# Zeroing of the bucket accumulators moved from a GpSimd memset to a broadcast DMA on the sync queue, and a deeper ring for the sorting one-hots

A Trainium2 kernel in raw Bass, reviewed for correctness before it was run.

## The reference

~~~python
import numpy as np
import jax
import jax.numpy as jnp
def _softmax(x, axis=-1):
    return jax.nn.softmax(x, axis=axis)
def _gelu(x):
    return jax.nn.gelu(x, approximate=True)
def _silu(x):
    return jax.nn.silu(x)
def _sigmoid(x):
    return jax.nn.sigmoid(x)
def _layernorm(x, axis=-1, eps=1e-05):
    m = jnp.mean(x, axis=axis, keepdims=True)
    v = jnp.var(x, axis=axis, keepdims=True)
    return (x - m) / jnp.sqrt(v + eps)
def _scatter_add(tgt, idx, src, axis=0):
    return tgt.at[idx].add(src)
def _segment_sum(src, seg, n):
    return jax.ops.segment_sum(src, seg, n)
kernel_name = 'mk_gnn_ffn_d1_gnn_r8_db278a'
def setup_inputs(seed: int=0):
    np.random.seed(seed)
    _w = jnp.asarray
    def _rec_inputs():
        import jax
        import jax.numpy as jnp
        _gk = jax.random.key(seed)
        x = -0.0006008 + 1.001 * jax.random.normal(jax.random.fold_in(_gk, 1), (1250, 512), jnp.float32)
        _s = jax.random.randint(jax.random.fold_in(_gk, 2), (20000,), 0, 1250, jnp.int32)
        _d = jax.random.randint(jax.random.fold_in(_gk, 3), (20000,), 0, 1250, jnp.int32)
        _loop = jnp.arange(1250, dtype=jnp.int32)
        src = jnp.concatenate([_s, _d, _loop])
        dst = jnp.concatenate([_d, _s, _loop])
        _o = jnp.argsort(dst, stable=True)
        src = src[_o]
        dst = dst[_o]
        edge_attr_20 = jax.random.uniform(jax.random.fold_in(_gk, 12), (41250, 20), jnp.float32, 0.0, 0.999999)
        edge_attr_3 = -0.0005747 + 0.998114 * jax.random.normal(jax.random.fold_in(_gk, 13), (41250, 3), jnp.float32)
        edge_weight = jax.random.uniform(jax.random.fold_in(_gk, 14), (41250,), jnp.float32, 0.0, 0.999973)
        return (x, src, dst, edge_attr_20, edge_attr_3, edge_weight)
    x, src, dst, edge_attr_20, edge_attr_3, edge_weight = _rec_inputs()
    def _L0_gnn_setup():
        import jax, jax.numpy as jnp
        import numpy as np
        N_ATOMS = 625
        N_EDGES = 6250
        C = 128
        F = 128
        N_RBF = 20
        LOG2 = float(np.log(2.0))
        Y0 = float(1.0 / np.sqrt(4.0 * np.pi))
        Y1_SCALE = float(np.sqrt(3.0 / (4.0 * np.pi)))
        def shifted_softplus(x):
            return jax.nn.softplus(x) - LOG2
        def _forward(x, idx_i, idx_j, f_ij, rcut_ij, r_ij, W_in2f_s, W_in2f_v, Wf1, bf1, Wf2, bf2, W1_s, W1_v, W2_s, W2_v):
            n = x.shape[0]
            e = r_ij.shape[0]
            xs = x[:, :C] @ (W_in2f_s / np.sqrt(C))
            xv = jnp.einsum('nci,cf->nfi', x[:, C:].reshape(n, C, 3), W_in2f_v) / np.sqrt(C)
            sj = xs[idx_j]
            vj = xv[idx_j]
            u = r_ij / jnp.linalg.norm(r_ij, axis=-1, keepdims=True)
            Yv = Y1_SCALE * u
            o0a = sj * Y0
            o0b = jnp.einsum('efi,ei->ef', vj, Yv) / np.sqrt(3.0)
            s2 = jnp.stack([o0a, o0b], axis=-1).reshape(e, 2 * F)
            ova = sj[:, :, None] * Yv[:, None, :]
            ovb = vj * Y0
            v2 = jnp.stack([ova, ovb], axis=2)
            w1 = jnp.cross(vj, Yv[:, None, :]) / np.sqrt(2.0)
            ax, ay, az = (vj[..., 0], vj[..., 1], vj[..., 2])
            bx, by, bz = (Yv[:, None, 0], Yv[:, None, 1], Yv[:, None, 2])
            t = jnp.stack([(ax * by + ay * bx) / np.sqrt(2.0), (ay * bz + az * by) / np.sqrt(2.0), (2.0 * az * bz - ax * bx - ay * by) / np.sqrt(6.0), (az * bx + ax * bz) / np.sqrt(2.0), (ax * bx - ay * by) / np.sqrt(2.0)], axis=-1)
            h = shifted_softplus(f_ij @ Wf1 + bf1)
            W = (h @ Wf2 + bf2) * rcut_ij[:, None]
            m_s = s2 * W[:, :2 * F]
            m_v = (v2.reshape(e, 2 * F, 3) * W[:, 2 * F:4 * F, None]).reshape(e, 6 * F)
            m_w = (w1 * W[:, 4 * F:5 * F, None]).reshape(e, 3 * F)
            m_t = (t * W[:, 5 * F:6 * F, None]).reshape(e, 5 * F)
            x_ij = jnp.concatenate([m_s, m_v, m_w, m_t], axis=1)
            agg = jax.ops.segment_sum(x_ij, idx_i, num_segments=n)
            S = agg[:, :2 * F] @ (W1_s / np.sqrt(2 * F))
            V = jnp.einsum('nmi,mc->nci', agg[:, 2 * F:8 * F].reshape(n, 2 * F, 3), W1_v) / np.sqrt(2 * F)
            S = shifted_softplus(S)
            S = S @ (W2_s / np.sqrt(C))
            V = jnp.einsum('nci,cd->ndi', V, W2_v) / np.sqrt(C)
            return jnp.concatenate([S, V.reshape(n, 3 * C)], axis=1)
        key = jax.random.key(seed)
        ks = jax.random.split(key, 16)
        f32 = jnp.float32
        x = jax.random.normal(ks[0], (N_ATOMS, 4 * C), f32)
        idx_i = jnp.sort(jax.random.randint(ks[1], (N_EDGES,), 0, N_ATOMS))
        idx_j = jax.random.randint(ks[2], (N_EDGES,), 0, N_ATOMS)
        f_ij = jax.random.uniform(ks[3], (N_EDGES, N_RBF), f32)
        rcut_ij = jax.random.uniform(ks[4], (N_EDGES,), f32)
        r_ij = jax.random.normal(ks[5], (N_EDGES, 3), f32)
        W_in2f_s = jax.random.normal(ks[6], (C, F), f32)
        W_in2f_v = jax.random.normal(ks[7], (C, F), f32)
        Wf1 = jax.random.normal(ks[8], (N_RBF, F), f32) / np.sqrt(N_RBF)
        bf1 = 0.1 * jax.random.normal(ks[9], (F,), f32)
        Wf2 = jax.random.normal(ks[10], (F, 6 * F), f32) / np.sqrt(F)
        bf2 = 0.1 * jax.random.normal(ks[11], (6 * F,), f32)
        W1_s = jax.random.normal(ks[12], (2 * F, C), f32)
        W1_v = jax.random.normal(ks[13], (2 * F, C), f32)
        W2_s = jax.random.normal(ks[14], (C, C), f32)
        W2_v = jax.random.normal(ks[15], (C, C), f32)
        return dict(x=x, idx_i=idx_i, idx_j=idx_j, f_ij=f_ij, rcut_ij=rcut_ij, r_ij=r_ij, W_in2f_s=W_in2f_s, W_in2f_v=W_in2f_v, Wf1=Wf1, bf1=bf1, Wf2=Wf2, bf2=bf2, W1_s=W1_s, W1_v=W1_v, W2_s=W2_s, W2_v=W2_v)
    _L0_gnn_all = _L0_gnn_setup()
    _L0_gnn_in = {k: v for k, v in _L0_gnn_all.items() if k in ('W_in2f_s', 'W_in2f_v', 'Wf1', 'bf1', 'Wf2', 'bf2', 'W1_s', 'W1_v', 'W2_s', 'W2_v')}
    del _L0_gnn_all
    def _L0_ffn_setup():
        import jax, jax.numpy as jnp
        import numpy as np
        B, L, H, E, F, C = (8, 1024, 512, 8, 1024, 2)
        key = jax.random.key(seed)
        ks = jax.random.split(key, 4)
        x = jax.random.normal(ks[0], (B, L, H), jnp.float32)
        Wg = jax.random.normal(ks[1], (H, E), jnp.float32) * H ** (-0.5)
        W1 = jax.random.normal(ks[2], (E, H, F), jnp.float32) * H ** (-0.5)
        b1 = jnp.zeros((E, F), jnp.float32)
        W2 = jax.random.normal(ks[3], (E, F, H), jnp.float32) * F ** (-0.5)
        b2 = jnp.zeros((E, H), jnp.float32)
        return {'x': x, 'Wg': Wg, 'W1': W1, 'b1': b1, 'W2': W2, 'b2': b2}
    _L0_ffn_all = _L0_ffn_setup()
    _L0_ffn_in = {k: v for k, v in _L0_ffn_all.items() if k in ('Wg', 'W1', 'b1', 'W2', 'b2')}
    del _L0_ffn_all
    return {'x': x, 'src': src, 'dst': dst, 'edge_attr_20': edge_attr_20, 'edge_attr_3': edge_attr_3, 'edge_weight': edge_weight, 'L0_gnn_W_in2f_s': _L0_gnn_in['W_in2f_s'], 'L0_gnn_W_in2f_v': _L0_gnn_in['W_in2f_v'], 'L0_gnn_Wf1': _L0_gnn_in['Wf1'], 'L0_gnn_bf1': _L0_gnn_in['bf1'], 'L0_gnn_Wf2': _L0_gnn_in['Wf2'], 'L0_gnn_bf2': _L0_gnn_in['bf2'], 'L0_gnn_W1_s': _L0_gnn_in['W1_s'], 'L0_gnn_W1_v': _L0_gnn_in['W1_v'], 'L0_gnn_W2_s': _L0_gnn_in['W2_s'], 'L0_gnn_W2_v': _L0_gnn_in['W2_v'], 'L0_ffn_Wg': _L0_ffn_in['Wg'], 'L0_ffn_W1': _L0_ffn_in['W1'], 'L0_ffn_b1': _L0_ffn_in['b1'], 'L0_ffn_W2': _L0_ffn_in['W2'], 'L0_ffn_b2': _L0_ffn_in['b2']}
def reference(x, src, dst, edge_attr_20, edge_attr_3, edge_weight, L0_gnn_W_in2f_s, L0_gnn_W_in2f_v, L0_gnn_Wf1, L0_gnn_bf1, L0_gnn_Wf2, L0_gnn_bf2, L0_gnn_W1_s, L0_gnn_W1_v, L0_gnn_W2_s, L0_gnn_W2_v, L0_ffn_Wg, L0_ffn_W1, L0_ffn_b1, L0_ffn_W2, L0_ffn_b2):
    import jax
    import jax.numpy as jnp
    def _L0_gnn_ref(x, idx_i, idx_j, f_ij, rcut_ij, r_ij, W_in2f_s, W_in2f_v, Wf1, bf1, Wf2, bf2, W1_s, W1_v, W2_s, W2_v):
        import jax, jax.numpy as jnp
        import numpy as np
        N_ATOMS = 625
        N_EDGES = 6250
        C = 128
        F = 128
        N_RBF = 20
        LOG2 = float(np.log(2.0))
        Y0 = float(1.0 / np.sqrt(4.0 * np.pi))
        Y1_SCALE = float(np.sqrt(3.0 / (4.0 * np.pi)))
        def shifted_softplus(x):
            return jax.nn.softplus(x) - LOG2
        def _forward(x, idx_i, idx_j, f_ij, rcut_ij, r_ij, W_in2f_s, W_in2f_v, Wf1, bf1, Wf2, bf2, W1_s, W1_v, W2_s, W2_v):
            n = x.shape[0]
            e = r_ij.shape[0]
            xs = x[:, :C] @ (W_in2f_s / np.sqrt(C))
            xv = jnp.einsum('nci,cf->nfi', x[:, C:].reshape(n, C, 3), W_in2f_v) / np.sqrt(C)
            sj = xs[idx_j]
            vj = xv[idx_j]
            u = r_ij / jnp.linalg.norm(r_ij, axis=-1, keepdims=True)
            Yv = Y1_SCALE * u
            o0a = sj * Y0
            o0b = jnp.einsum('efi,ei->ef', vj, Yv) / np.sqrt(3.0)
            s2 = jnp.stack([o0a, o0b], axis=-1).reshape(e, 2 * F)
            ova = sj[:, :, None] * Yv[:, None, :]
            ovb = vj * Y0
            v2 = jnp.stack([ova, ovb], axis=2)
            w1 = jnp.cross(vj, Yv[:, None, :]) / np.sqrt(2.0)
            ax, ay, az = (vj[..., 0], vj[..., 1], vj[..., 2])
            bx, by, bz = (Yv[:, None, 0], Yv[:, None, 1], Yv[:, None, 2])
            t = jnp.stack([(ax * by + ay * bx) / np.sqrt(2.0), (ay * bz + az * by) / np.sqrt(2.0), (2.0 * az * bz - ax * bx - ay * by) / np.sqrt(6.0), (az * bx + ax * bz) / np.sqrt(2.0), (ax * bx - ay * by) / np.sqrt(2.0)], axis=-1)
            h = shifted_softplus(f_ij @ Wf1 + bf1)
            W = (h @ Wf2 + bf2) * rcut_ij[:, None]
            m_s = s2 * W[:, :2 * F]
            m_v = (v2.reshape(e, 2 * F, 3) * W[:, 2 * F:4 * F, None]).reshape(e, 6 * F)
            m_w = (w1 * W[:, 4 * F:5 * F, None]).reshape(e, 3 * F)
            m_t = (t * W[:, 5 * F:6 * F, None]).reshape(e, 5 * F)
            x_ij = jnp.concatenate([m_s, m_v, m_w, m_t], axis=1)
            agg = jax.ops.segment_sum(x_ij, idx_i, num_segments=n)
            S = agg[:, :2 * F] @ (W1_s / np.sqrt(2 * F))
            V = jnp.einsum('nmi,mc->nci', agg[:, 2 * F:8 * F].reshape(n, 2 * F, 3), W1_v) / np.sqrt(2 * F)
            S = shifted_softplus(S)
            S = S @ (W2_s / np.sqrt(C))
            V = jnp.einsum('nci,cd->ndi', V, W2_v) / np.sqrt(C)
            return jnp.concatenate([S, V.reshape(n, 3 * C)], axis=1)
        return _forward(x, idx_i, idx_j, f_ij, rcut_ij, r_ij, W_in2f_s, W_in2f_v, Wf1, bf1, Wf2, bf2, W1_s, W1_v, W2_s, W2_v)
    def _L0_ffn_ref(x, Wg, W1, b1, W2, b2):
        import jax, jax.numpy as jnp
        import numpy as np
        B, L, H, E, F, C = (8, 1024, 512, 8, 1024, 2)
        b, l, h = x.shape
        e = Wg.shape[1]
        k = min(max(int(l * C / e), 1), l)
        S = jax.nn.softmax(x @ Wg, axis=-1)
        St = jnp.swapaxes(S, 1, 2)
        G, I = jax.lax.top_k(St, k)
        ex = jnp.take_along_axis(x[:, None], I[..., None], axis=2)
        hmid = jax.nn.gelu(jnp.einsum('bekh,ehf->bekf', ex, W1) + b1[None, :, None, :], approximate=False)
        out = jnp.einsum('bekf,efh->bekh', hmid, W2) + b2[None, :, None, :]
        vals = G[..., None] * out
        new_x = jnp.zeros_like(x).at[jnp.arange(b)[:, None, None], I].add(vals)
        return new_x
    x = x + _L0_gnn_ref(_layernorm(x, axis=-1), src, dst, edge_attr_20, edge_weight, edge_attr_3, L0_gnn_W_in2f_s, L0_gnn_W_in2f_v, L0_gnn_Wf1, L0_gnn_bf1, L0_gnn_Wf2, L0_gnn_bf2, L0_gnn_W1_s, L0_gnn_W1_v, L0_gnn_W2_s, L0_gnn_W2_v)
    x = x + _L0_ffn_ref(_layernorm(x, axis=-1)[None], L0_ffn_Wg, L0_ffn_W1, L0_ffn_b1, L0_ffn_W2, L0_ffn_b2)[0]
    return x
_drawn_inputs = setup_inputs
def setup_inputs(seed=0):
    import zlib
    import numpy as np
    out = dict(_drawn_inputs(seed))
    spreads = {'L0_ffn_b1': (0.0, 0.286), 'L0_ffn_b2': (0.0, 0.1)}
    factors = {}
    for name, (base, spread) in spreads.items():
        noise = np.random.default_rng([zlib.crc32(name.encode()), seed]).standard_normal(out[name].shape)
        drawn = base * np.exp(spread * noise) if base else spread * noise
        out[name] = jnp.asarray(drawn.astype(out[name].dtype))
    for name, factor in factors.items():
        out[name] = (out[name] * factor).astype(out[name].dtype)
    return out
~~~

## The kernel before

This version passed the check below.

Parts that the change does not touch are left out, as marked.

~~~python
import math
from contextlib import ExitStack
import numpy as np
import concourse.bass as bass
from concourse import mybir
from concourse.alu_op_type import AluOpType as ALU
F32 = mybir.dt.float32
I32 = mybir.dt.int32
BF16 = mybir.dt.bfloat16
F16 = mybir.dt.float16
ACT = mybir.ActivationFunctionType
AX = mybir.AxisListType
P = 128
NODES, HID, FDIM, EDGES, RBF = 1250, 512, 128, 41250, 20
BLOCKS = 10
BP = NODES // BLOCKS
BUCKETS = 20
WIDE = 64
NCOLS = -(-EDGES // P)
PADDED = NCOLS * P
TAIL = -(-(PADDED - EDGES) // P)
PLANES = 5
QUAD = 4
TILES = -(-((EDGES + BUCKETS * (P - 1)) // P) // QUAD) * QUAD
QUADS = TILES // QUAD
TCOLS = -(-TILES // P)
OH_RING = 16
BESIDE = 12
POSITIVE = -(-NCOLS // 2)
LEAST = 46
FRACTION = 7
SIGN = 256
FAR = 4
def column(n):
    return n // 2 + POSITIVE * (n % 2)
RING = 3
GRING = 6
PRING = 4
SRING = 2
BODIES = QUADS // RING
REC = 32
PARTS = 4
R_W, R_VEC, R_LOCAL, R_DST = 20, 21, 24, 25
MAGIC = 12582912.0
INVALID = 64.0
EPS = 1e-5
LOG2 = math.log(2.0)
Y0 = 1.0 / math.sqrt(4.0 * math.pi)
Y1 = math.sqrt(3.0 / (4.0 * math.pi))
EXPERTS, FFN = 8, 1024
CAP = max(NODES * 2 // EXPERTS, 1)
RCH = 3
RP = CAP // RCH
HK, FK = HID // P, FFN // P
SEARCH, UNROLL = 15, 5
TOK = 6
W_A, W_Q, W_D, W_B = range(4)
P_A, P_D, P_Q, P_B, PRODS = 0, 1, 4, 5, 8
SUM_A, SUM_D0, SUM_C0, SUM_B = 0, 1, 4, 7
SUMS = 8 * BP
# ... lines 61 to 74 left out
def build(nc, x, src, rec_in, w_s, w_v, wf1, bf1, wf2, bf2, w1s, w1v, w2s, w2v,
          wg, wu, bu, wd, bd, out):
    ctx = ExitStack()
    with ctx:
        def sb(name, shape, dtype=F32):
            return ctx.enter_context(nc.sbuf_tensor(name, shape, dtype))
        def sem(name):
            return ctx.enter_context(nc.semaphore(name))
        table_d = nc.dram_tensor("table_d", [NODES, HID], F32, kind="Internal").ap()
        rec_d = nc.dram_tensor("rec_d", [1 + PADDED, REC], F32, kind="Internal").ap()
        xn_d = nc.dram_tensor("xn_d", [NODES, HID], F32, kind="Internal").ap()
        region_u = sb("region_u", [P, NCOLS * REC])
        region_r = sb("region_r", [P, 2 * HK * FFN])
        region_s = sb("region_s", [P, 2 * BLOCKS * HID])
        region_x = sb("region_x", [P, BLOCKS * HID])
        unsorted = region_u[:, :].rearrange("p (j r) -> p j r", r=REC)
        x_sb = region_s[:, 0:BLOCKS * HID].rearrange("p (t h) -> p t h", t=BLOCKS)
        tab_sb = region_s[:, BLOCKS * HID:2 * BLOCKS * HID].rearrange("p (t h) -> p t h", t=BLOCKS)
        sums = region_s[:, 0:BUCKETS * HID]
        sums_t = region_u[:, 0:BLOCKS * SUMS]
        x1 = region_x[0:BP, :].rearrange("p (t h) -> p t h", t=BLOCKS)
        def by_bucket(flat):
            return flat.rearrange("p (b j) -> p b j", b=BUCKETS)
        masks = region_x[:, 0:BUCKETS * NCOLS // 2].bitcast(BF16)
        at_planes = BUCKETS * NCOLS // 2
        planes = region_x[:, at_planes:at_planes + PLANES * NCOLS].rearrange("p (k j) -> p k j", k=PLANES)
        squares = region_x[:, 0:4 * NCOLS].rearrange("p (k j) -> p k j", k=4)
        target, local, bucket, bad, place = (planes[:, k, :] for k in range(PLANES))
        scan = region_r[:, 0:BUCKETS * NCOLS]
        at_slots = OH_RING * TILES // 2
        at_far = at_slots + OH_RING * P // 2
        tile_oh = region_r[:, 0:at_slots].bitcast(BF16).rearrange("p (g t) -> p g t", g=OH_RING)
        slot_oh = region_r[:, at_slots:at_far].bitcast(BF16).rearrange("p (g s) -> p g s", g=OH_RING)
        far = region_r[:, at_far:at_far + FAR * P // 2].bitcast(BF16).rearrange("p (g s) -> p g s", g=FAR)
        gath = sb("gath", [P, GRING, HID])
        prod = sb("prod", [P, PRING, PRODS, FDIM])
        oneh = sb("oneh", [P, PRING, 4, WIDE])
# ... lines 112 to 114 left out
        soft = sb("soft", [P, 2, QUAD * P])
        c_rep = sb("c_rep", [P, 4 * FDIM])
        h_flat = h_t[:, :, :].rearrange("p a b -> p (a b)")
        src_i = soft[:, 0, 0:NCOLS].bitcast(I32)
# ... lines 119 to 122 left out
        cnt, before, total, off, ends, tiles, upto, base, row_at = (
            h_flat[:, k * BUCKETS:(k + 1) * BUCKETS] for k in range(9))
        at_map = 9 * BUCKETS
        bucket_le = h_flat[:, at_map:at_map + TCOLS * BUCKETS].rearrange("p (k b) -> p k b", k=TCOLS)
        ident = sb("ident", [P, P])
        lower = sb("lower", [P, P])
# ... lines 129 to 154 left out
        PS = ctx.enter_context(nc.psum_tensor("PS", [P, 8, 512], F32))
        ps_w = [PS[:, bank, :] for bank in (2, 3, 5, 6)]
        ps_h = PS[:, 4, :]
        ps_t = PS[:, 7, 0:P]
        ps_c = PS[:, 5, 0:2 * BUCKETS]
        ps_inv = PS[:, 1, 0:TILES]
        ps_d = PS[:, 7, :]
# ... lines 162 to 168 left out
        pe_passed = sem("pe_passed")
        s_null = sem("s_null")
        s_vec = sem("s_vec")
        s_recd = sem("s_recd")
# ... lines 173 to 179 left out
        s_tabe = sem("s_tabe")
        s_table = sem("s_table")
        s_wready = sem("s_wready")
        s_cps = sem("s_cps")
# ... lines 184 to 192 left out
        s_mapped = sem("s_mapped")
        s_zero = sem("s_zero")
        recs_in = [sem(f"recs_in{r}") for r in range(RING)]
        rows_in = [sem(f"rows_in{g}") for g in range(GRING)]
# ... lines 197 to 258 left out
        GROUP = 4
        xn_t = [at[:, 0:HK * GROUP * BP].rearrange("p (k n) -> p k n", k=HK) for at in (prod_f, gath_f[:, 2 * 4 * BP:])]
        logits_t = region_s[0:EXPERTS, BLOCKS * HID:BLOCKS * HID + NODES]
        bu_raw = sb("bu_raw", [EXPERTS * FK, P])
        bu_col = sb("bu_col", [P, EXPERTS * FK])
        xn = region_s[0:BP, 0:BLOCKS * HID].rearrange("p (t h) -> p t h", t=BLOCKS)
        up_w = [r[:, 0:HK * FFN].rearrange("p (k f) -> p k f", k=HK) for r in (region_u, region_r)]
        dn_w = [r[:, HK * FFN:2 * HK * FFN].rearrange("p (k h) -> p k h", k=FK) for r in (region_u, region_r)]
# ... lines 267 to 269 left out
        rank_oh = region_s[0:BP, at_oh:at_oh + BLOCKS * CAP // 2].bitcast(BF16).rearrange("p (t r) -> p t r", t=BLOCKS)
        ex_rows = region_x[0:RP, 0:2 * RCH * HID].rearrange("p (a c h) -> p a c h", a=2, c=RCH)
        bd_sb = region_x[0:RP, 2 * RCH * HID:2 * RCH * HID + 2 * HID].rearrange("p (a h) -> p a h", a=2)
        y_sb = gath_f[0:RP, :].rearrange("p (a c h) -> p a c h", a=2, c=RCH)
        GE = BLOCKS * EXPERTS
# ... lines 275 to 294 left out
            k = HK // PARTS
            rows = wu[bass.ds(e, 1), part * k * P:(part + 1) * k * P, :].rearrange("a (k p) f -> p (a k) f", p=P)
            sp.dma_start(up_w[slot][:, part * k:(part + 1) * k, :], rows).then_inc(w_up[slot], 16)
        def load_down(sp, e, slot, part):
            k = FK // PARTS
            rows = wd[bass.ds(e, 1), part * k * P:(part + 1) * k * P, :].rearrange("a (k p) h -> p (a k) h", p=P)
            sp.dma_start(dn_w[slot][:, part * k:(part + 1) * k, :], rows).then_inc(w_dn[slot], 16)
        with nc.Block() as block:
            @block.sync
            def _(sp):
                sp.dma_start(src_i, src).then_inc(s_src, 16)
                sp.dma_start(unsorted, rec_in).then_inc(s_edges, 16)
                sp.dma_start(x_sb[0:BP], x.rearrange("(p t) h -> p t h", t=BLOCKS)).then_inc(s_x, 16)
                sp.wait_ge(s_wready, 1)
                for to, of in ((w_in[:, 0, :], w_s), (w_in[:, 1, :], w_v),
                               *((wf1_sb[k * REC:k * REC + RBF, k, :], wf1) for k in range(QUAD)),
                               (wf2_raw, wf2[:, 0:4 * FDIM]),
                               (bf2_raw, bf2.rearrange("(a n) -> a n", a=1)[:, 0:4 * FDIM].to_broadcast(
                                   [96, 4 * FDIM])),
                               (b1col[:, 0:1], bf1.rearrange("(p a) -> p a", a=1)),
                               (w1_sb[:, 0], w1s.rearrange("(f k) c -> f k c", k=2)),
                               (w1_sb[:, 1], w1v.rearrange("(f k) c -> f k c", k=2)),
                               (w2_sb[:, 0, :], w2s), (w2_sb[:, 1, :], w2v),
                               (wg_sb[:, :, :], wg.rearrange("(k p) e -> p k e", p=P))):
                    sp.dma_start(to, of).then_inc(s_small, 16)
                sp.wait_ge(s_null, 1)
                sp.dma_start(rec_d[0:1, :], null[0:1, :]).then_inc(s_recd, 16)
                sp.wait_ge(s_vec, 1)
                sp.dma_start(rec_d[1:1 + PADDED].rearrange("(p j) r -> p j r", p=P), unsorted).then_inc(s_recd, 16)
                for t in range(0, BLOCKS, 2):
                    sp.wait_ge(s_tabe, t + 2)
                    sp.dma_start(table_d.rearrange("(p t) h -> p t h", t=BLOCKS)[:, t:t + 2, :],
                                 tab_sb[0:BP, t:t + 2, :]).then_inc(s_table, 16)
                sp.dma_start(bu_raw[:, :], bu.rearrange("e (k f) -> (e k) f", f=P)).then_inc(s_bu, 16)
                for t in range(0, BLOCKS, 2):
                    sp.wait_ge(prod_ready, 8 * QUAD + 2 * QUAD * t)
                    sp.dma_start(x1[:, t:t + 2, :], x.rearrange("(p t) h -> p t h", t=BLOCKS)[:, t:t + 2, :]
                                 ).then_inc(s_x1, 16)
                for part in range(2 * PARTS):
                    sp.wait_ge(prod_ready, (32 + 3 * part) * QUAD)
                    (load_up, load_down)[part // PARTS](sp, 1, 1, part % PARTS)
            @block.gpsimd
            def _(pool):
                link = Chain(pool, s_pool)
                nc.gpsimd.iota(iota_i[:, :], pattern=[[1, TILES]], base=0, channel_multiplier=0).then_inc(s_const, 1)
                for at, n, base_ in ((0, POSITIVE, LEAST), (POSITIVE, NCOLS - POSITIVE, SIGN + LEAST),
                                     (NCOLS, POSITIVE, SIGN + LEAST)):
                    nc.gpsimd.iota(name_i[:, at:at + n], pattern=[[1 << FRACTION, n]], base=base_ << FRACTION,
                                   channel_multiplier=1).then_inc(s_const, 1)
                nc.gpsimd.iota(tile_i[:, :], pattern=[[P, TCOLS]], base=0, channel_multiplier=1).then_inc(s_const, 1)
                link(nc.gpsimd.memset(lower[:, :], 1.0))
                nc.gpsimd.affine_select(out=lower[:, :], in_=lower[:, :], compare_op=ALU.is_gt, fill=0.0,
                                        base=0, pattern=[[1, P]], channel_multiplier=-1).then_inc(s_const, 1)
                nc.gpsimd.memset(ones[:, :], 1.0).then_inc(s_const, 1)
                nc.gpsimd.memset(null[:, :], 0.0).then_inc(s_null, 1)
                link(nc.gpsimd.memset(ident[:, :], 0.0))
                nc.gpsimd.affine_select(out=ident[:, :], in_=ident[:, :], compare_op=ALU.not_equal, fill=1.0,
                                        base=0, pattern=[[-1, P]], channel_multiplier=1).then_inc(s_const, 1)
                pool.wait_ge(s_table, 16 * (BLOCKS // 2))
                nc.gpsimd.memset(sums, 0.0).then_inc(s_zero, 1)
                def gather_record(t):
                    q, k = t // QUAD, t % QUAD
                    if q >= RING:
                        hold(pool, prod_ready, t - RING * QUAD + 1, pool_passed)
                        pool.wait_ge(ohy_ready, t - RING * QUAD + 1)
                    nc.gpsimd.indirect_dma_start(
                        out=recs[:, q % RING, k, :], out_offset=None, in_=rec_d,
                        in_offset=bass.IndirectOffsetOnAxis(ap=inv_i[:, t:t + 1], axis=0),
                        bounds_check=PADDED, oob_is_err=False).then_inc(recs_in[q % RING], 16)
                def gather_source(t):
                    q, k = t // QUAD, t % QUAD
                    if k == 0:
                        hold(pool, recs_in[q % RING], 16 * QUAD * (q // RING + 1), pool_passed)
                    if t >= GRING:
                        hold(pool, prod_ready, t - GRING + 1, pool_passed)
                    nc.gpsimd.indirect_dma_start(
                        out=gath[:, t % GRING, :], out_offset=None, in_=table_d,
                        in_offset=bass.IndirectOffsetOnAxis(
                            ap=recs[:, q % RING, k, R_DST:R_DST + 1].bitcast(I32), axis=0),
                        bounds_check=NODES - 1, oob_is_err=False).then_inc(rows_in[t % GRING], 16)
                pool.wait_ge(s_recd, 32)
                hold(pool, i_ready, 1, pool_passed)
                pool.wait_ge(s_wready, 2)
                for t in range(GRING):
                    gather_record(t)
                for t in range(TILES):
                    if t + GRING < TILES:
                        gather_record(t + GRING)
                    gather_source(t)
            @block.scalar
            def _(act):
                def evacuate_x(t):
                    act.wait_ge(s_xt, t + 1)
# ... lines 388 to 398 left out
                    nc.scalar.activation(far[:, m % FAR, :], iota_h[:, 0:P], ACT.Abs, bias=bucket[:, j:j + 1],
                                         scale=-1.0).then_inc(i_far, 1)
                def slot_one_hot(m):
                    n = 2 * m
                    j = column(n)
                    act.wait_ge(i_far, m + 1)
                    if n >= OH_RING:
                        act.wait_ge(i_done, n - OH_RING + 1)
                    nc.scalar.activation(slot_oh[:, n % OH_RING, :], far[:, m % FAR, :], ACT.Relu, bias=name[:, j:j + 1],
                                         scale=minus_name[:, j:j + 1]).then_inc(i_slot, 1)
                def slot_columns(first, last):
                    turns = range(first // 2, -(-last // 2))
                    for m in turns:
                        distance(m)
                        if m > turns[0]:
                            slot_one_hot(m - 1)
                    slot_one_hot(turns[-1])
                act.wait_ge(s_sq, 1)
                nc.scalar.activation(squares[:, 0, :], squares[:, 3, :], ACT.Sqrt).then_inc(s_rt, 1)
                act.wait_ge(s_sq, 2)
                nc.scalar.activation(rstd[0:BP, 1, :], rstd[0:BP, 0, :], ACT.Sqrt).then_inc(s_rt, 1)
                evacuate_x(0)
                evacuate_x(1)
                for t in range(BLOCKS):
                    evacuate_table(t)
                    if t + 2 < BLOCKS:
                        evacuate_x(t + 2)
                    slot_columns(BESIDE * t, BESIDE * (t + 1))
                slot_columns(BESIDE * BLOCKS, NCOLS)
                nc.scalar.preload_act_table_set("natural_log_exp_and_others")
                act.wait_ge(s_wready, 2)
                act.sem_inc(rec_t_ready, 1)
                act.wait_ge(s_cps, 3)
                nc.scalar.copy(c_rep[:, :], ps_d).then_inc(s_cps, 1)
                def evacuate_records(q, r):
                    act.wait_ge(t_done, q + 1)
                    nc.scalar.copy(rec_t[:, r, :], ps_t).then_inc(rec_t_ready, 1)
                def size_of_z(q):
                    act.wait_ge(m1_done, q + 1)
                    nc.scalar.activation(soft[:, 0, :], ps_h, ACT.Abs, bias=b1col[:, 0:1]).then_inc(soft_chain, 1)
                def exp_of_z(q):
                    act.wait_ge(soft_chain, 2 * q + 1)
                    nc.scalar.activation(soft[:, 0, :], soft[:, 0, :], ACT.Exp, scale=-1.0).then_inc(soft_chain, 1)
                def log_of_z(q, first=False):
                    act.wait_ge(soft_chain, 2 * q + 2)
                    if not first:
                        act.wait_ge(h_ready, q)
                    nc.scalar.activation(soft[:, 1, :], soft[:, 0, :], ACT.Ln, bias=1.0).then_inc(ln_ready, 1)
                def scaled_one_hots(t, r, k, slot):
                    act.wait_ge(oh_ready, t + 1)
                    for i in range(3):
                        last = nc.scalar.activation(oneh[:, slot, 1 + i, :], oneh[:, slot, 0, :], ACT.Copy,
                                                    scale=recs[:, r, k, R_VEC + i:R_VEC + i + 1])
                    last.then_inc(ohy_ready, 1)
                def seed(t, slot):
                    act.wait_ge(prod_ready, t - PRING + 1)
                    nc.scalar.copy(ps_w[slot], c_rep[:, :]).then_inc(seeded, 1)
                def step(q, r, ahead=True):
                    nxt, t = (r + 1) % RING, QUAD * q + QUAD
                    if not ahead:
                        return
                    evacuate_records(q + 1, nxt)
                    seed(t, 0)
                    seed(t + 1, 1)
                    size_of_z(q + 1)
                    exp_of_z(q + 1)
                    seed(t + 2, 2)
# ... lines 466 to 483 left out
            def _(dve):
# ... lines 485 to 496 left out
                def count_edges():
                    link(nc.vector.tensor_copy(target, src_i))
                    rounded(local, target, 1.0 / BUCKETS, -0.475)
                    link(nc.vector.scalar_tensor_tensor(out=bucket, in0=local, scalar=-float(BUCKETS), in1=target,
                                                        op0=ALU.mult, op1=ALU.add))
                    link(nc.vector.tensor_scalar(bad[:, tail], target[:, tail], NODES - 0.5, INVALID, ALU.is_ge, ALU.mult))
                    link(nc.vector.tensor_tensor(bucket[:, tail], bucket[:, tail], bad[:, tail], ALU.add))
                    for b in range(BUCKETS):
                        link.add(nc.vector.tensor_scalar(by_bucket(masks)[:, b, :], bucket, float(b), None, ALU.is_equal))
                    link.wait()
                    link(nc.vector.tensor_tensor_scan(scan, masks, masks, 0.0, ALU.add, ALU.bypass))
                    link(nc.vector.tensor_copy(ends, by_bucket(scan)[:, :, NCOLS - 1]))
                    link.add(nc.vector.tensor_copy(cnt[:, 0:1], ends[:, 0:1]))
                    link.add(nc.vector.tensor_tensor(cnt[:, 1:], ends[:, 1:], ends[:, :-1], ALU.subtract))
                    link.wait()
                    dve.sem_inc(s_tot, 1)
                def place_buckets():
                    dve.wait_ge(s_base, 1)
                    link(nc.vector.tensor_copy(h_flat[:, BUCKETS:3 * BUCKETS], ps_c))
                    rounded(tiles, total, 1.0 / P, 0.498)
                    link(nc.vector.tensor_tensor_scan(upto, tiles, tiles, 0.0, ALU.add, ALU.bypass))
# ... lines 518 to 522 left out
                def place_edges():
                    at = by_bucket(scan)
                    for b in range(BUCKETS):
                        link.add(nc.vector.scalar_tensor_tensor(out=at[:, b, :], in0=at[:, b, :], scalar=off[:, b:b + 1],
                                                                in1=by_bucket(masks)[:, b, :], op0=ALU.add, op1=ALU.mult))
                    link.wait()
                    for to, of in ((slice(0, 10), slice(10, 20)), (slice(0, 5), slice(5, 10)),
# ... lines 530 to 548 left out
                def directions():
                    dve.wait_ge(s_rt, 1)
                    vec = unsorted[:, :, R_VEC:R_VEC + 3]
                    newton_rsqrt(squares[:, 1, :], squares[:, 3, :], squares[:, 0, :], squares[:, 2, :])
                    link(nc.vector.tensor_tensor(vec, vec, squares[:, 1, :].unsqueeze(2).to_broadcast([P, NCOLS, 3]),
                                                 ALU.mult))
                    dve.sem_inc(s_vec, 1)
                def map_tiles():
                    link(nc.vector.tensor_copy(tile_f[:, 0], tile_i[:, :]))
                    link(nc.vector.tensor_tensor(bucket_le, tile_f[:, 0].unsqueeze(2).to_broadcast([P, TCOLS, BUCKETS]),
                                                 upto.unsqueeze(1).to_broadcast([P, TCOLS, BUCKETS]), ALU.is_ge))
                    link(nc.vector.tensor_reduce(tile_f[:, 1], bucket_le, AX.X, ALU.add))
                    link(nc.vector.tensor_scalar(tile_f[:, 1], tile_f[:, 1], BUCKETS - 1.0, float(HID), ALU.min, ALU.mult))
                    dve.sem_inc(s_map, 1)
                def column_one_hots(n):
                    slot, j = n % OH_RING, column(n)
                    if n >= OH_RING:
                        dve.wait_ge(i_done, n - OH_RING + 1)
                    last = nc.vector.tensor_scalar(tile_oh[:, slot, :], iota_h[:, 0:TILES], target[:, j:j + 1], None,
                                                   ALU.is_equal)
# ... lines 569 to 607 left out
                                            rstd[0:BP, 2, t:t + 1], ALU.subtract, ALU.mult).then_inc(s_xn, 1)
                dve.wait_ge(s_small, 16 * (10 + QUAD))
                link(nc.vector.tensor_scalar(w_in[:, :, :], w_in[:, :, :], 1.0 / math.sqrt(FDIM), None, ALU.mult))
                half = 2 * FDIM
                def by_parts(out_, raw):
                    for to, at, f in ((W_A, 0, Y0), (W_Q, half, Y1), (W_B, 1, Y1 / math.sqrt(3.0)), (W_D, half + 1, Y0)):
                        link(nc.vector.tensor_scalar(out_[:, to, :], raw[:, at:at + half - 1:2], f, None, ALU.mult))
                by_parts(wf2_sb, wf2_raw)
                by_parts(crow, bf2_raw)
                link(nc.vector.tensor_scalar(b1col[:, 1:2], b1col[:, 0:1], -1.0, None, ALU.mult))
                link(nc.vector.tensor_scalar(b1col[:, 2:3], b1col[:, 0:1], LOG2, None, ALU.subtract))
                link(nc.vector.tensor_scalar(b1rep[:, :], ones[:, 0:96], b1col[:, 2:3], None, ALU.mult))
                link(nc.vector.tensor_scalar(w2_sb[:, 0, :], w2_sb[:, 0, :], 1.0 / math.sqrt(FDIM), None, ALU.mult))
                link(nc.vector.tensor_scalar(w2_sb[:, 1, :], w2_sb[:, 1, :],
                                             1.0 / math.sqrt(FDIM * 2 * FDIM), None, ALU.mult))
                link(nc.vector.memset(c_sb[:, :], 0.0))
                link(nc.vector.memset(ones_c[:, :], 1.0))
                dve.sem_inc(s_cps, 1)
                dve.wait_ge(s_cps, 2)
                link(nc.vector.tensor_tensor(crow, crow, ps_d[0:96, :].rearrange("p (k f) -> p k f", k=4), ALU.add))
                for n in range(3):
                    link(nc.vector.tensor_copy(cpart, crow))
                    link(nc.vector.tensor_copy(c_sb[32 * n:32 * n + 1, :],
                                               cpart[32 * n:32 * n + 1].rearrange("p k f -> p (k f)")))
                    link(nc.vector.tensor_tensor(crow, crow, cpart, ALU.subtract))
                dve.sem_inc(s_wready, 1)
                for j in range(NCOLS):
                    column_one_hots(j)
                dve.wait_ge(s_mapped, 1)
                link(nc.vector.tensor_copy(map_i[:, :], PS[0:1, 4, 0:TCOLS * P]))
                dve.wait_ge(i_done, NCOLS)
                read_names()
                dve.sem_inc(i_ready, 1)
                dve.wait_ge(s_zero, 1)
                def hidden(q, r):
                    dve.wait_ge(ln_ready, q + 1)
                    nc.vector.scalar_tensor_tensor(out=h_t[:, r, :], in0=ps_h, scalar=b1col[:, 1:2],
                                                   in1=soft[:, 1, :], op0=ALU.max, op1=ALU.add).then_inc(h_ready, 1)
                def one_hot(t, r, k, slot, body, first=False):
                    rec = recs[:, r, k, :]
                    dve.wait_ge(recs_in[r], 16 * QUAD * body + 16 * QUAD)
                    if not first:
                        dve.wait_ge(s_done, 2 * t - 2 * PRING + 2)
                    nc.vector.tensor_scalar(oneh[:, slot, 0, :], iota_f[:, :], rec[:, R_LOCAL:R_LOCAL + 1],
                                            rec[:, R_W:R_W + 1], ALU.is_equal, ALU.mult).then_inc(oh_ready, 1)
                def products(t, r, k, slot, body):
                    g, turn = (QUAD * r + k) % GRING, (QUAD * r + k) // GRING
                    s, v = gath[:, g, 0:FDIM], gath[:, g, FDIM:].rearrange("p (i f) -> p i f", i=3)
                    w = ps_w[slot].rearrange("p (k f) -> p k f", k=4)
                    dve.wait_ge(rows_in[g], body * 32 + 16 * turn + 16)
                    dve.wait_ge(w_ready, t + 1)
                    nc.vector.tensor_tensor(prod[:, slot, P_A:P_Q + 1:P_Q - P_A, :], w[:, W_A:W_Q + 1, :],
                                            s.unsqueeze(1).to_broadcast([P, 2, FDIM]), ALU.mult)
                    nc.vector.tensor_tensor(prod[:, slot, P_D:P_D + 3, :],
                                            w[:, W_D:W_D + 1, :].to_broadcast([P, 3, FDIM]), v, ALU.mult)
                    nc.vector.tensor_tensor(prod[:, slot, P_B:P_B + 3, :],
                                            w[:, W_B:W_B + 1, :].to_broadcast([P, 3, FDIM]), v, ALU.mult
                                            ).then_inc(prod_ready, 1)
                def flush(t, bank, first=False):
                    at = dve.value_load(map_i[0:1, bass.ds(t, 1)], min_val=0, max_val=(BUCKETS - 1) * HID)
                    dve.wait_ge(s_done, 2 * t + 2)
                    if not first:
                        dve.wait_ge(flushed, t)
                    block = sums[:, bass.ds(at, HID)]
                    nc.vector.tensor_tensor(block, block, PS[:, bank, :], ALU.add).then_inc(flushed, 1)
                def step(q, r, body, ahead=True):
                    nxt, nbody = (r + 1) % RING, body + (r + 1) // RING
# ... lines 675 to 694 left out
            def _(pe):
                pe.wait_ge(s_const, 8)
                pe.wait_ge(s_tot, 1)
                nc.tensor.matmul(ps_c[:, 0:BUCKETS], lower[:, :], cnt, start=True, stop=True)
                nc.tensor.matmul(ps_c[:, BUCKETS:2 * BUCKETS], ones[:, :], cnt, start=False, stop=True,
                                 skip_group_check=True).then_inc(s_base, 1)
                def transpose_x(t):
# ... lines 702 to 704 left out
                    for k in range(4):
                        cols = x_sb[0:BP, t, 0:FDIM] if k == 0 else x_sb[0:BP, t, FDIM + k - 1:HID:3]
                        last = nc.tensor.transpose(PS[:, 2 + t % 2, k * BP:(k + 1) * BP], cols, ident[0:BP, 0:BP])
                    last.then_inc(s_xt, 1)
# ... lines 709 to 717 left out
                def add_column(n):
                    slot = n % OH_RING
                    pe.wait_ge(i_oh, n + 1)
                    if n % 2 == 0:
# ... lines 722 to 803 left out
        def take_sums(copy, b, bank):
            n = -(-(NODES - b) // BUCKETS)
            at = b % BLOCKS * SUMS
            to = sums_t[:, at:at + SUMS].rearrange("p (g k n) -> p g k n", g=2, k=4)[:, :, :, b // BLOCKS:b // BLOCKS + 2 * n - 1:2]
            return copy(to, PS[:, bank, :].rearrange("p (k g n) -> p g k n", k=4, g=2)[:, :, :, 0:n])
        with nc.Block() as block:
            @block.sync
            def _(sp):
# ... lines 812 to 818 left out
                sp.dma_start(xn_d.rearrange("(p t) h -> p t h", t=BLOCKS), xn).then_inc(s_xnd, 16)
            @block.gpsimd
            def _(pool):
                nc.gpsimd.iota(tok_i[:, 0, :], pattern=[[0, BLOCKS]], base=0, channel_multiplier=1).then_inc(g_tok, 1)
                nc.gpsimd.iota(tok_i[:, 1, :], pattern=[[1, BLOCKS]], base=0, channel_multiplier=0).then_inc(g_tok, 1)
            @block.scalar
            def _(act):
# ... lines 826 to 866 left out
            def _(dve):
# ... lines 868 to 876 left out
                def residual(t):
                    dve.wait_ge(n_c, t + 1)
                    r = PS[0:BP, 4 + t % 2, :]
                    nc.vector.tensor_tensor(x1[:, t, 0:FDIM], x1[:, t, 0:FDIM], r[:, 0:FDIM], ALU.add)
                    v = x1[:, t, FDIM:HID].rearrange("p (d i) -> p i d", i=3)
                    nc.vector.tensor_tensor(v, v, r[:, FDIM:HID].rearrange("p (i d) -> p i d", i=3),
                                            ALU.add).then_inc(n_x1, 1)
                    dve.wait_ge(n_x1, t + 1)
# ... lines 885 to 915 left out
                link(nc.vector.tensor_copy(rsel[:, :].rearrange("k (t e) -> k t e", e=EXPERTS),
                                           ident[0:EXPERTS, 0:EXPERTS].unsqueeze(1).to_broadcast(
                                               [EXPERTS, BLOCKS, EXPERTS])))
                dve.sem_inc(g_pr, 1)
# ... lines 920 to 925 left out
                link(nc.vector.tensor_reduce(red[:, 0, :], logits, AX.X, ALU.max))
                link(nc.vector.tensor_tensor(probs[:, :, :], logits, red[:, 0, :].unsqueeze(2).to_broadcast(
                    [BP, BLOCKS, EXPERTS]), ALU.subtract))
                dve.sem_inc(n_z, 1)
                dve.wait_ge(n_ez, 1)
                link(nc.vector.tensor_reduce(red[:, 0, :], probs[:, :, :], AX.X, ALU.add))
                link(nc.vector.reciprocal(red[:, 1, :], red[:, 0, :]))
                link(nc.vector.tensor_tensor(probs[:, :, :], probs[:, :, :], red[:, 1, :].unsqueeze(2).to_broadcast(
                    [BP, BLOCKS, EXPERTS]), ALU.mult))
                dve.sem_inc(g_pr, 1)
# ... lines 936 to 939 left out
                for k in range(2):
                    link(nc.vector.tensor_copy(tok[:, :, :, k], tok_i[:, k, :].unsqueeze(1).to_broadcast(
                        [BP, EXPERTS, BLOCKS])))
                link(nc.vector.tensor_copy(rest[:, :, :], probs[:, :, :].rearrange("p t e -> p e t")))
# ... lines 944 to 951 left out
                def search_step(i):
                    nc.vector.tensor_tensor(cand[:, 0, :], thr[:, :].to_broadcast([GE, 4]), adds,
                                            ALU.bitwise_or).then_inc(b_ch, 1)
                    dve.wait_ge(b_ch, 3 * i + 1)
# ... lines 956 to 994 left out
            def _(pe):
                def transpose_sums(t):
                    for b, bank, free in ((t, (0, 6)[t % 2], n_fa), (t + BLOCKS, (1, 7)[t % 2], n_fd)):
                        if t >= 2:
                            pe.wait_ge(free, t - 1)
                        for k in range(4):
                            at = b * HID + k * P
                            last = nc.tensor.transpose(PS[:, bank, k * P:(k + 1) * P], sums[:, at:at + P], ident[:, :])
                        last.then_inc(n_t, 1)
                def first_weights(t):
# ... lines 1005 to 1084 left out
        with nc.Block() as block:
            @block.sync
            def _(sp):
                def biases(e, slot):
                    sp.dma_start(bd_sb[:, slot, :], bd[bass.ds(e, 1), :].to_broadcast([RP, HID])).then_inc(w_bd[slot], 16)
                sp.wait_ge(s_out0, 16)
                for slot in range(2):
                    biases(slot, slot)
                with sp.Fori(0, EXPERTS // 2 - 1) as i:
                    for slot in range(2):
# ... lines 1095 to 1101 left out
                        biases(e + 2, slot)
            @block.gpsimd
            def _(pool):
                pool.wait_ge(s_out0, 16)
                pool.wait_ge(s_xnd, 16)
                pool.sem_inc(f_free, 2)
                def gather(e, slot):
                    pool.wait_ge(f_tx, 4 * e + 4)
                    hold(pool, l_idx, e + 1, pool_passed)
                    for c in range(RCH):
                        nc.gpsimd.indirect_dma_start(
                            out=ex_rows[:, slot, c, :], out_offset=None, in_=xn_d,
                            in_offset=bass.IndirectOffsetOnAxis(ap=idx_e[:, slot, c:c + 1], axis=0),
# ... lines 1115 to 1121 left out
                def settle(e):
                    pool.wait_ge(f_add, 16 * RCH * e + 16 * RCH)
                    pool.sem_inc(f_free, 1)
                gather(0, 0)
# ... lines 1126 to 1264 left out
def kernel(x, src, dst, edge_attr_20, edge_attr_3, edge_weight, L0_gnn_W_in2f_s, L0_gnn_W_in2f_v,
# ... lines 1266 to 1286 left out
    aps = {name: nc.dram_tensor(name, a.shape, mybir.dt.from_np(a.dtype), kind="ExternalInput").ap()
           for name, a in inputs.items()}
    out = nc.dram_tensor("out", [NODES, HID], F32, kind="ExternalOutput").ap()
# ... lines 1290 to 1293 left out
~~~

## The change

The accumulators in `sums` were cleared by one large GpSimd memset in front of the gathers. The new version clears only the small tile `c_rep` on GpSimd, and the sync queue copies it into all twenty buckets with a stride-0 source, so the Pool queue is free for its gathers. ScalarE and VectorE wait on the DMA's count of 16 before they overwrite `c_rep` or use `sums`. `OH_RING` grows from 16 to 32 so the producers of the sorting one-hots can run further ahead of TensorE.

~~~diff
--- before.py
+++ after.py
@@ -23,9 +23,9 @@
 QUAD = 4
 TILES = -(-((EDGES + BUCKETS * (P - 1)) // P) // QUAD) * QUAD
 QUADS = TILES // QUAD
 TCOLS = -(-TILES // P)
-OH_RING = 16
+OH_RING = 32
 BESIDE = 12
 POSITIVE = -(-NCOLS // 2)
 LEAST = 46
 FRACTION = 7
@@ -324,8 +324,11 @@
                 for t in range(0, BLOCKS, 2):
                     sp.wait_ge(s_tabe, t + 2)
                     sp.dma_start(table_d.rearrange("(p t) h -> p t h", t=BLOCKS)[:, t:t + 2, :],
                                  tab_sb[0:BP, t:t + 2, :]).then_inc(s_table, 16)
+                sp.wait_ge(s_null, 2)
+                sp.wait_ge(s_table, 16 * (BLOCKS // 2))
+                sp.dma_start(by_bucket(sums), c_rep[:, :].unsqueeze(1).to_broadcast([P, BUCKETS, HID])).then_inc(s_zero, 16)
                 sp.dma_start(bu_raw[:, :], bu.rearrange("e (k f) -> (e k) f", f=P)).then_inc(s_bu, 16)
                 for t in range(0, BLOCKS, 2):
                     sp.wait_ge(prod_ready, 8 * QUAD + 2 * QUAD * t)
                     sp.dma_start(x1[:, t:t + 2, :], x.rearrange("(p t) h -> p t h", t=BLOCKS)[:, t:t + 2, :]
@@ -346,13 +349,12 @@
                 nc.gpsimd.affine_select(out=lower[:, :], in_=lower[:, :], compare_op=ALU.is_gt, fill=0.0,
                                         base=0, pattern=[[1, P]], channel_multiplier=-1).then_inc(s_const, 1)
                 nc.gpsimd.memset(ones[:, :], 1.0).then_inc(s_const, 1)
                 nc.gpsimd.memset(null[:, :], 0.0).then_inc(s_null, 1)
+                nc.gpsimd.memset(c_rep[:, :], 0.0).then_inc(s_null, 1)
                 link(nc.gpsimd.memset(ident[:, :], 0.0))
                 nc.gpsimd.affine_select(out=ident[:, :], in_=ident[:, :], compare_op=ALU.not_equal, fill=1.0,
                                         base=0, pattern=[[-1, P]], channel_multiplier=1).then_inc(s_const, 1)
-                pool.wait_ge(s_table, 16 * (BLOCKS // 2))
-                nc.gpsimd.memset(sums, 0.0).then_inc(s_zero, 1)
                 def gather_record(t):
                     q, k = t // QUAD, t % QUAD
                     if q >= RING:
                         hold(pool, prod_ready, t - RING * QUAD + 1, pool_passed)
@@ -428,8 +430,9 @@
                 nc.scalar.preload_act_table_set("natural_log_exp_and_others")
                 act.wait_ge(s_wready, 2)
                 act.sem_inc(rec_t_ready, 1)
                 act.wait_ge(s_cps, 3)
+                act.wait_ge(s_zero, 16)
                 nc.scalar.copy(c_rep[:, :], ps_d).then_inc(s_cps, 1)
                 def evacuate_records(q, r):
                     act.wait_ge(t_done, q + 1)
                     nc.scalar.copy(rec_t[:, r, :], ps_t).then_inc(rec_t_ready, 1)
@@ -637,9 +640,9 @@
                 link(nc.vector.tensor_copy(map_i[:, :], PS[0:1, 4, 0:TCOLS * P]))
                 dve.wait_ge(i_done, NCOLS)
                 read_names()
                 dve.sem_inc(i_ready, 1)
-                dve.wait_ge(s_zero, 1)
+                dve.wait_ge(s_zero, 16)
                 def hidden(q, r):
                     dve.wait_ge(ln_ready, q + 1)
                     nc.vector.scalar_tensor_tensor(out=h_t[:, r, :], in0=ps_h, scalar=b1col[:, 1:2],
                                                    in1=soft[:, 1, :], op0=ALU.max, op1=ALU.add).then_inc(h_ready, 1)
~~~

## The check

The check is the build for the chip, then a run in the instruction-level simulator with its race detector on. The run must end, and the outputs must be finite and agree with the reference within bounds. The ways it can end:

A. it passes
B. a data race: two accesses to the same memory (SBUF, PSUM or DRAM) that nothing orders, a PSUM bank conflict among them
C. a semaphore race: a wait that different increments can meet, or an increment or clear that is not ordered with a wait and can change what the wait sees
D. deadlock or hang: instructions wait on each other for ever, whether the build finds the cycle, the simulator stops, or the run times out
E. NaN or inf turns up in an output or on the way
F. wrong values: finite, but they differ from the reference by more than the check allows
G. a read of memory that was never written or still holds another tile's data, or an access out of bounds
H. the build refuses the kernel: no space, an operand or instruction that the hardware rules do not allow, or a check of the builder such as low-precision accumulation
I. the chip stops the program with an error

## The review, before the run

**Order of `table_d` (least trusted).**
- The sync queue writes it in five DMAs, each ending in `.then_inc(s_table, 16)`. Pool reads it in `gather_source` with `in_=table_d`.
- Before the change, Pool's program held `pool.wait_ge(s_table, 16 * (BLOCKS // 2))` in front of the memset. That wait guarded the memset, and it also put all 80 counts ahead of every later gather on the Pool queue. The change moves it to `sp`, and the Pool block is shown whole, so no other wait on `s_table` remains there.
- Besides Pool's own `s_pool` waits, the waits still ahead of `gather_source(0)` are `s_recd` 32, `i_ready` 1, `s_wready` 2 and `recs_in[0]`. For t = 0..5 the `prod_ready` hold does not apply, because `t >= GRING` is false.
- `s_recd` covers only the `rec_d` DMAs, which are issued before the table DMAs. `recs_in` counts Pool's own record gathers.
- `i_ready` comes from VectorE after `i_done`. That leads back through TensorE to ScalarE's one-hots, the last of which follow every `evacuate_table`. So it shows that `tab_sb` was filled, not that the DMA out of it landed.
- `s_wready` 2 comes from the weight preparation, where no visible line waits on `s_table`.
- The new edge `s_table` → `s_zero` reaches VectorE only at `dve.wait_ge(s_zero, 16)`, after `dve.sem_inc(i_ready, 1)`. It reaches ScalarE after all `slot_columns`. Neither can order the first six gathers.
- From t = 6 on, `prod_ready` implies `s_zero` and therefore the table. Six gathers of 128 rows each have no ordering against the writes to `table_d`. The sort's remaining columns probably give the DMAs time to land, so values may well be right, but a happens-before detector should report it. The Trainium skill's page "DMA: Bandwidth & Descriptors" says only the full completion count shows that data landed, and a dependent DMA needs that wait.

**`sums` over `x_sb` and `tab_sb`.** The DMA covers all 10240 columns of `region_s`. `sp` waits for `s_table` 80, which includes the reads of `tab_sb`. Behind it, `s_tabe` covers the transposes of `x_sb`. VectorE's `flush` follows `s_zero` 16. Safe.

**`c_rep`.** Pool's memset gives the second `s_null`, and `sp.wait_ge(s_null, 2)` precedes the DMA. ScalarE's copy waits for `s_zero` 16, which closes both the overwrite after the DMA's read and the overwrite after the memset. A hidden alias of `c_rep` onto early integer scratch would be a second race; nothing shown establishes one.

**Semaphore counts.** `s_null` gets two in-order increments from one engine, waited for as 1 and 2. `s_zero` gets one DMA of 16, and both visible waits ask for 16. Safe.

**Deadlock.** `sp` waits for table DMAs it has already issued and an early Pool memset. ScalarE has done all table evacuations before its new wait. No cycle.

**Shapes.** `by_bucket(sums)` is [128, 20, 512]; the source is [128, 512] broadcast to the same shape, float32 on both sides. A repeated source is allowed and the destination names each element once.

**`OH_RING` = 32.** `TILES` is 344, so `at_slots` = 5504, `at_far` = 7552 and `far` ends at 7808, within the 8192 columns of `region_r`. The visible ring waits use the symbol. `scan` ends at 6460 and already overlapped these tiles. The expert-weight loads into `region_r` follow `prod_ready`, which follows `i_done`. An unseen alias in columns 4032 to 7808 is the only doubt.

**Numerics.** Zero is still the starting value and no arithmetic changed.

Chances: A 13%, B 78%, C 2%, D 1%, E 1%, F 2%, G 1%, H 2%, I 0%.

Forecast: B.

## The result

The version failed with a data race.

~~~text
RaceCondition: Single-core race (core 0)
READ(table_d) without proper synchronization with prior op WRITE(table_d) that updates s_table to 32, but this READ only waited on s_table >= 0. Both are SDMA packets (numbered per (queue, engine) ring, over the whole run, in the order their producers registered them): prior is packets on HWDGE queue of SP (qSPDynamicHW) engines 0,1,2,3,4 (#20 on engine 0); current is packet #7 on SWDGE queue 0 (qPoolDynamic) engine 0: different DMA queues, and nothing but a waited semaphore orders packets across queues. Remedy: wait the earlier DMA's semaphore before issuing the later one.
Prior Instruction I-77 :  SP DMACopy wait:S[s_tabe]>=4 out=[dt.float32@table_d_set+1024:[[5120, 125], [1, 1024]]] in=[dt.float32@region_s_set+6144:[[10240, 125], [1, 1024]]] queue=qSPDynamicHW mode=Copy oob_is_err=True cce_op=AluOpType.bypass single_packet=False ant_dge_precooked=True  update:S[s_table]+=16
Current Instruction I-161 :  PL DMACopy out=[dt.float32@gath_set:[[3072, 128], [1, 512]]] in=[dt.float32@table_d_set:[[512, 1250], [1, 512]], dt.int32@recs_set+25:[[384, 128], [1, 1]], R[Pool_val_1249_159]] queue=qPoolDynamic mode=Copy oob_is_err=False cce_op=AluOpType.bypass single_packet=False ant_dge_precooked=False  update:S[rows_in0]+=16
~~~

## The repair

A later version passed the same check. Against the failing version:

~~~diff
--- before.py
+++ after.py
@@ -348,18 +348,19 @@
                 link(nc.gpsimd.memset(lower[:, :], 1.0))
                 nc.gpsimd.affine_select(out=lower[:, :], in_=lower[:, :], compare_op=ALU.is_gt, fill=0.0,
                                         base=0, pattern=[[1, P]], channel_multiplier=-1).then_inc(s_const, 1)
                 nc.gpsimd.memset(ones[:, :], 1.0).then_inc(s_const, 1)
                 nc.gpsimd.memset(null[:, :], 0.0).then_inc(s_null, 1)
                 nc.gpsimd.memset(c_rep[:, :], 0.0).then_inc(s_null, 1)
                 link(nc.gpsimd.memset(ident[:, :], 0.0))
                 nc.gpsimd.affine_select(out=ident[:, :], in_=ident[:, :], compare_op=ALU.not_equal, fill=1.0,
                                         base=0, pattern=[[-1, P]], channel_multiplier=1).then_inc(s_const, 1)
+                pool.wait_ge(s_table, 16 * (BLOCKS // 2))
                 def gather_record(t):
                     q, k = t // QUAD, t % QUAD
                     if q >= RING:
                         hold(pool, prod_ready, t - RING * QUAD + 1, pool_passed)
                         pool.wait_ge(ohy_ready, t - RING * QUAD + 1)
                     nc.gpsimd.indirect_dma_start(
                         out=recs[:, q % RING, k, :], out_offset=None, in_=rec_d,
                         in_offset=bass.IndirectOffsetOnAxis(ap=inv_i[:, t:t + 1], axis=0),
                         bounds_check=PADDED, oob_is_err=False).then_inc(recs_in[q % RING], 16)
~~~

## Why

**The fault.** `table_d` in DRAM is filled by five DMAs on the sync queue, each ending in `.then_inc(s_table, 16)`. It is read by the Pool queue's `gather_source`, through `in_=table_d`. Before the change, the Pool program held `pool.wait_ge(s_table, 16 * (BLOCKS // 2))` directly above `nc.gpsimd.memset(sums, 0.0)`. That wait served two purposes: it kept the memset off `tab_sb` while the DMAs still read it, and it stood ahead of every gather on Pool. The change took the wait out together with the memset and put an equal wait on `sp` for the new zeroing DMA. The second purpose was lost.

**The instructions named.** The prior instruction writes at `table_d_set+1024`, waits `S[s_tabe]>=4` and brings `s_table` to 32. That is the loop trip t = 2: `t + 2` is 4, and 2 × 512 is 1024.

The current instruction writes `gath` at offset 0, reads its index at `recs_set+25` and updates `rows_in0`.
- Offset 25 is `R_DST` in record ring slot 0 with k = 0, so t is a multiple of 12.
- From t = 6 on, `hold(pool, prod_ready, t - GRING + 1, pool_passed)` applies. The first count of `prod_ready` comes after `dve.wait_ge(s_zero, 16)`, and the zeroing DMA is issued after `sp.wait_ge(s_table, 16 * (BLOCKS // 2))`.
- That leaves t = 0, the first source gather.

**Why nothing else orders them.** In front of `gather_source(0)` Pool waits, besides its own `s_pool` waits, for `s_recd` 32, `i_ready`, `s_wready` 2 and `recs_in[0]`.
- `s_recd` belongs to DMAs issued before the table DMAs, and the completion of those says nothing about later ones.
- `i_ready` is raised by VectorE before its own wait on `s_zero`.
- `recs_in` counts Pool's own record gathers.

None of these carries a count of `s_table`, which is the message's "only waited on s_table >= 0". By the same reading the gathers for t = 1 to 5 lack the order as well, but the tool stopped at one pair.

**The repair.** Its single added line, `pool.wait_ge(s_table, 16 * (BLOCKS // 2))`, stands above all gathers in Pool's program. Eighty is five full completions, so every table write has landed before any read is issued. This cures the fault; it does not merely quiet the check.

The repair leaves the deeper `OH_RING`, the memset of `c_rep`, the broadcast DMA into `sums` and both waits for `s_zero` 16 as they were. That version passed, so none of them was the cause. The wait on `sp` is still needed for its own reason: it keeps the zeroing DMA from overwriting `tab_sb` under the table DMAs.

**Other places for the wait.** The record gathers do not read `table_d`, so the same wait just before the first `gather_source` would cover the race too (not run). Moving VectorE's wait for `s_zero` above `dve.sem_inc(i_ready, 1)` would also bring the order to Pool (not run).

**Not settled.** The evidence does not say why the tool names the second table write rather than another of the five. It also does not say whether the gathers would have read wrong rows in this run, because the detector ended it first.

## On a chip

It could do harm on a chip: the Trainium skill's page "DMA: Bandwidth & Descriptors" says that only a waited completion semaphore orders a dependent DMA, so the first gathers could fetch rows of `table_d` that have not landed and give wrong values without an error. How often that would happen depends on how long the sort delays Pool after the table DMAs are issued, and no run on a chip is shown.

## The review in hindsight

The review was right in letter and cause. The deciding step was to ask what else the moved wait had protected: "That wait guarded the memset, and it also put all 80 counts ahead of every later gather on the Pool queue."

It then listed the remaining waits in front of `gather_source(0)`, Pool's own `s_pool` waits aside, and found none that carries `s_table`; for `s_wready` it could say so only of the visible lines, and the tool's "only waited on s_table >= 0" confirms it. It did not accept the new `s_table` → `s_zero` edge as a substitute, because VectorE takes it only "after `dve.sem_inc(i_ready, 1)`".

It also bounded the fault to t = 0 to 5 through `prod_ready`. The gather the tool names is t = 0, inside that range. Its closures for `sums`, `c_rep`, the semaphore counts and `OH_RING` agree with the repaired version, which kept all of these and passed.

## What to carry to other kernels

When an instruction moves to another queue and takes its wait with it, list every later instruction on the old queue that relied on that wait, not only the one that moved. For each of them, look for another chain of waits to the same semaphore count. An edge that another engine picks up after it has already released the reader does not count. A DMA that reads what an earlier DMA wrote, on another queue or on the same one, is ordered by the writer's full completion count in its own chain of waits; placing both on the same queue is not a substitute.
